# A change to a kernel

A Trainium2 kernel in raw Bass. Each change is traced through the code before it is run; then its result is given, and at the end why.

## The inputs

From the reference program:

~~~python
kernel_name = 'mk_vit_tower_d2_tok_img512_r4_c2bea9'
~~~

The reference program's inputs, by name, type and shape:

~~~text
x: float32 [32, 3, 96, 96]
L0_tok_W_main: float32 [64, 768]
L0_tok_b_main: float32 [64]
L0_tok_W_sx: float32 [16, 768]
L0_tok_b_sx: float32 [16]
L0_tok_W_sy: float32 [16, 768]
L0_tok_b_sy: float32 [16]
L0_tok_ln_g: float32 [128]
L0_tok_ln_b: float32 [128]
L0_attn_Wq: float32 [128, 128]
L0_attn_Wk: float32 [128, 128]
L0_attn_Wv: float32 [128, 128]
L0_attn_Wo: float32 [128, 128]
L0_attn_W1: float32 [512, 128]
L0_attn_b1: float32 [512]
L0_attn_W2: float32 [128, 512]
L0_attn_b2: float32 [128]
L0_attn_g1: float32 [128]
L0_attn_be1: float32 [128]
L0_attn_g2: float32 [128]
L0_attn_be2: float32 [128]
L0_ffn_W1: float32 [128, 128]
L0_ffn_b1: float32 [128]
L0_ffn_W2: float32 [128, 128]
L0_ffn_b2: float32 [128]
L1_attn_K1_w: float32 [128, 128]
L1_attn_K1_b: float32 [128]
L1_attn_Q1_w: float32 [128, 128]
L1_attn_K2_w: float32 [128, 128]
L1_attn_K2_b: float32 [128]
L1_attn_Q2_w: float32 [128, 128]
L1_attn_V_w: float32 [128, 128]
L1_attn_lambda_q1: float32 [8, 1]
L1_attn_lambda_k1: float32 [8, 1]
L1_attn_lambda_q2: float32 [8, 1]
L1_attn_lambda_k2: float32 [8, 1]
L1_attn_gn_w: float32 [128]
L1_attn_gn_b: float32 [128]
L1_attn_out_w: float32 [128, 128]
L1_attn_out_b: float32 [128]
L1_ffn_ln1_g: float32 [128]
L1_ffn_ln1_b: float32 [128]
L1_ffn_wq: float32 [128, 128]
L1_ffn_wk: float32 [128, 128]
L1_ffn_wv: float32 [128, 128]
L1_ffn_wo: float32 [128, 128]
L1_ffn_ln2_g: float32 [128]
L1_ffn_ln2_b: float32 [128]
L1_ffn_wr: float32 [128, 64]
L1_ffn_w1: float32 [64, 128, 512]
L1_ffn_b1: float32 [64, 512]
L1_ffn_w2: float32 [64, 512, 128]
L1_ffn_b2: float32 [64, 128]
~~~

## The kernel

This version passes the check below. Parts that the changes do not touch are left out, as marked.

~~~python
from contextlib import ExitStack
import numpy as np
import concourse.bass as bass
from concourse import mybir
ALU = mybir.AluOpType
ACT = mybir.ActivationFunctionType
F32 = mybir.dt.float32
BF16 = mybir.dt.bfloat16
U32 = mybir.dt.uint32
AX_X = mybir.AxisListType.X
D = 128
H = 8
HD = D // H
QUADS = 4
IMG = 32
CH, PX, GRID = 3, 16, 6
SEQ = GRID * GRID
T = IMG * SEQ
NB = 4
IB = IMG // NB
TB = T // NB
# ... lines 22 to 24 left out
PAIRS = IB // 2
HALF = 64
SROWS = HALF + SEQ
F0 = 512
FC = F0 // D
E, FF = 64, 512
# ... lines 31 to 131 left out
ORDER_FOUND = """
# ... lines 133 to 151 left out
    dif_sums2:3 gn_center:2 moe_qk:1 dif_mix:3 moe_v:0 dif_flip:3 gn_var:2 gn_rstd:2 gn_apply:2 moe_scores:0
    dif_pv:3 dif_out:2 moe_v:1 gn_sum:3 moe_norm_a:2 moe_sums:0 gn_center:3 moe_norm_b:2 moe_scores:1 dif_base:3
    moe_flip:0 gn_var:3 gn_rstd:3 moe_sums:1 moe_pv:0 gn_apply:3 moe_out:0 moe_turn:2 rt_norm_a:0 rt_norm_b:0
    dif_out:3 moe_norm_a:3 moe_flip:1 moe_qk:2 rt_turn:0 moe_pv:1 rt_store:0 moe_norm_b:3 moe_v:2 moe_out:1
    moe_turn:3 rt_norm_a:1 rt_logits:0 rt_gate:0 moe_qk:3 rt_norm_b:1 rt_store:1 moe_scores:2 rt_count:0 rt_gm:0
    rt_turn:1 moe_v:3 moe_sums:2 moe_scores:3 moe_flip:2 moe_sums:3 rt_logits:1 rt_gate:1 moe_pv:2
    moe_out:2 moe_flip:3 rt_norm_a:2 rt_count:1 rt_norm_b:2 moe_pv:3 moe_out:3 rt_gm:1 rt_norm_a:3 rt_turn:2
# ... lines 159 to 166 stand in the diff
        "dif_turn": 1, "dif_qk": 4, "dif_v": 2, "dif_flip": PAIRS, "dif_pv": 1, "gn_sum": 1, "gn_var": 1, "dif_out": 1,
# ... lines 168 to 200 stand in the diff
            return ctx.enter_context(nc.sbuf_tensor(name, shape, dt))
        def sem(name):
            return ctx.enter_context(nc.semaphore(name))
        SC = PAIRS * 2 * SEQ
        scores = ctx.enter_context(nc.psum_tensor("scores", [D, QUADS, 512], F32))
# ... lines 206 to 228 left out
        ex = second.take([2, QUADS, SC])
        probs = second.take([2, QUADS, PAIRS, 2, HALF])
        pT = second.take([2, QUADS, PAIRS, 2, SEQ])
        ctxT = second.take([T])
        second.at = max(second.at, first.at)
        qT = second.take([2, 2, TB])
        kT = second.take([2, TB])
        rot_a = second.take([2, TB])
        rot_b = second.take([2, TB])
# ... lines 238 to 295 left out
        names = """const_in patch_weights_in rows_in weights_in lambdas_in late_in zero_in tok_back v_pads probs_pads scores_zero
            tri_made before_made z_raw z_biased tok_added h_norm var rstd_ready
# ... lines 298 to 304 stand in the diff
        back_in = [sem(f"back_in{b}") for b in range(NB)]
        slots_sent = [sem(f"slots_sent{b}") for b in range(NB)]
        x_in = [sem(f"x_in{b}") for b in range(NB)]
# ... lines 308 to 323 left out
            eng.wait_ge(bank_full[n % 4], n // 4 + 1)
            return banks[n % 4]
# ... lines 326 to 348 stand in the diff
        class Steps:
            def __init__(self, eng, s):
# ... lines 351 to 376 left out
        def _(sp):
# ... lines 378 to 398 left out
            for c in range(len(CHUNKS)):
                at = slice(chunk_at[c], chunk_at[c + 1])
                sp.dma_start(xrows[0:CAP, at, :], xslot.rearrange("(e s) c -> s e c", s=CAP)[:, at, :]).then_inc(rows_here[c], 16)
# ... lines 402 to 411 left out
            for b in range(NB):
                sp.wait_ge(S["final_ready"], b + 1)
                sp.dma_start(out.rearrange("i s c -> (i s) c").rearrange("(n p) c -> p n c", p=TP)[:, TPB * b:TPB * b + TPB, :],
                             tiles(res, b)).then_inc(S["stored"], 16)
            sp.wait_ge(S["stored"], 16 * NB)
        @block.gpsimd
        def _(pool):
# ... lines 419 to 427 left out
            pool.tensor_copy(before16[:, :], const("before", TP)).then_inc(S["before_made"], 1)
            pool.wait_ge(S["before_made"], 1)
            st.link(pool.memset(mid[:, :, :], 0.0))
# ... lines 431 to 441 stand in the diff
                m = mv[:, TPB * b:TPB * b + TPB, 0]
                n = rstd[:, TPB * b:TPB * b + TPB, 2]
                st.step(pool.tensor_scalar(n, m, -1.0, None, ALU.mult))
                st.link(pool.tensor_scalar(r, v, EPS, None, ALU.add))
                st.link(pool.tensor_tensor(r, r, minus_half[0:TP, 0:TPB], ALU.pow))
                if not twice:
                    pool.tensor_tensor(n, n, r, ALU.mult).then_inc(S["rstd_ready"], 1)
                    return
                st.step(pool.tensor_tensor(n, n, r, ALU.mult))
                st.link(pool.tensor_tensor(r2, r, r, ALU.mult))
# ... lines 452 to 459 stand in the diff
                    pool.wait_ge(S["patch_weights_in"], 32)
                    for n, name in enumerate(("L1_attn_K1_b", "L1_attn_K2_b")):
# ... lines 462 to 466 left out
                    for name in ("L0_ffn_W1", "L0_ffn_W2"):
                        w = block_of(name)
# ... lines 469 to 475 stand in the diff
                if stage == "tok_norm_b":
                    pool.wait_ge(S["normed"], normed_count["tok", b])
# ... lines 478 to 480 left out
                    pool.tensor_tensor(tiles(h, b), tiles(h, b), row("L0_tok_ln_b"), ALU.add).then_inc(S["h_norm"], 1)
                if stage == "x2_norm_b":
                    pool.wait_ge(S["normed"], normed_count["x2", b])
                    st.link(pool.tensor_tensor(tiles(norm, b), tiles(norm, b), row("L0_attn_g2"), ALU.mult))
                    pool.tensor_tensor(tiles(norm, b), tiles(norm, b), row("L0_attn_be2"), ALU.add).then_inc(S["x2_ready"], 1)
                if stage in ("mix_base", "dif_base"):
                    pool.wait_ge(S["var"], var_of[name + "_norm_a", b])
                    pool.tensor_tensor(tiles(mid, b), tiles(h, b), row("L0_ffn_b2" if stage[0] == "m" else "L1_attn_out_b"), ALU.add
                                       ).then_inc(S["base_ready"], 1)
# ... lines 490 to 499 left out
                if stage == "rt_count":
                    pool.wait_ge(S["normed"], normed_count["rt", b])
# ... lines 502 to 517 left out
                if stage == "rt_gm":
# ... lines 519 to 522 left out
                    pool.tensor_tensor(gm[:, t, :], oh[:, t, 0, :], oh[:, t, 1, :], ALU.add).then_inc(S["gm_ready"], 1)
                if stage == "rt_store":
                    pool.wait_ge(S["out_added"], out_count["moe_out", b])
# ... lines 526 to 549 stand in the diff
                    st.link(pool.tensor_scalar(gn_s[:, 3, im], gn_s[:, 3, im], EPS, None, ALU.add))
                    st.link(pool.tensor_tensor(gn_s[:, 3, im], gn_s[:, 3, im], minus_half[:, 0:1].broadcast_to([D, IB]), ALU.pow))
                    pool.tensor_scalar(gn_s[:, 3, im], gn_s[:, 3, im], col("L1_attn_gn_w"), 0.0, ALU.mult, ALU.add
                                       ).then_inc(S["gn_ready"], 1)
                if stage == "x1_affine":
                    if b == 0:
                        pool.wait_ge(S["zero_in"], 32)
                    pool.wait_ge(S["normed"], normed_count["x1", b])
                    st.link(pool.tensor_tensor(tiles(mid, b), tiles(norm, b), row("L0_attn_g1"), ALU.mult))
                    st.link(pool.tensor_tensor(tiles(mid, b), tiles(mid, b), row("L0_attn_be1"), ALU.add))
                    pool.tensor_tensor(tiles(mid, b), tiles(mid, b), row("L0_attn_b2"), ALU.add).then_inc(S["affine_ready"], 1)
# ... lines 561 to 567 left out
        def _(pe):
            def mm(o, a, b, start=True, stop=True):
                return nc.tensor.matmul(o, a, b, start=start, stop=stop)
            def turn(stage, b):
# ... lines 572 to 574 left out
                pe.wait_ge(S["normed"], normed_count[stage.split("_")[0], b])
# ... lines 576 to 588 left out
            def values(stage, b, w):
                for half in range(2):
                    job = (stage, b, half)
                    o = fill(pe, job)
                    for i in range(IB // 2):
# ... lines 594 to 600 stand in the diff
                    pe.wait_ge(S["scores_zero"], 1)
                for p in range(PAIRS):
                    for a in range(2):
                        t = SEQ * (2 * p + a)
                        for q in range(QUADS):
# ... lines 606 to 615 stand in the diff
                    for q in range(QUADS):
                        last = nc.tensor.transpose(o[:, SROWS * q:SROWS * (q + 1)],
# ... lines 618 to 627 stand in the diff
                        i = 2 * p + a
                        for q in range(QUADS):
# ... lines 630 to 640 stand in the diff
                    if b == 0:
# ... lines 642 to 658 left out
                elif stage == "rope_qk":
                    pe.wait_ge(S["x_turned"], turned_count["src", b])
                    if b == 0:
                        pe.wait_ge(S["weights_in"], 16)
                    for j, w in enumerate(("L0_attn_Wq", "L0_attn_Wq_rot", "L0_attn_Wk", "L0_attn_Wk_rot")):
                        features((stage, b, j), block_of(w), b)
                elif stage == "rope_v":
                    if b == 0:
# ... lines 667 to 691 stand in the diff
                    pe.wait_ge(S["x_turned"], turned_count["mix", b])
                    if b == 0:
# ... lines 694 to 700 stand in the diff
                    for j, w in enumerate(("L1_attn_Q1_w", "L1_attn_K1_w", "L1_attn_Q2_w", "L1_attn_K2_w")):
                        features((stage, b, j), block_of(w), b)
                elif stage == "dif_v":
# ... lines 704 to 713 stand in the diff
                    pe.wait_ge(S["gn_stat"], gn_n[stage, b])
                    mm(o[:, 0:IB], const("group"), gn_s[:, 0, IB * b:IB * b + IB]).then_inc(filled(job), 1)
                elif stage == "gn_var":
                    job = (stage, b, 0)
                    o = fill(pe, job)
                    pe.wait_ge(S["gn_stat"], gn_n[stage, b])
                    mm(o[:, 0:IB], const("group"), gn_s[:, 2, IB * b:IB * b + IB]).then_inc(filled(job), 1)
                elif stage == "dif_out":
                    pe.wait_ge(S["square_ready"], square_n["gn_apply", b])
                    tokens((stage, b, 0), ctx_tile, [block_of("L1_attn_out_w")])
                elif stage == "moe_qk":
                    pe.wait_ge(S["x_turned"], turned_count["moe", b])
                    for j in range(2):
                        features((stage, b, j), block_of(("L1_ffn_wq", "L1_ffn_wk")[j]), b)
# ... lines 728 to 737 stand in the diff
                        pe.wait_ge(S["before_made"], 1)
                    pe.wait_ge(S["x_turned"], turned_count["rt", b])
                    tokens((stage, b, 0), lambda k, i: x_of(stage, b)[:, TP * i:TP * i + TP], [wr[:, :]], width=E)
                elif stage == "rt_count":
# ... lines 742 to 745 left out
                    for i in range(TPB):
                        to = o[0:TP, E * i:E * i + E]
# ... lines 748 to 752 left out
            def bias_turn(b):
                pe.wait_ge(S["gm_ready"], b + 1)
                if b >= 1:
                    pe.wait_ge(S["gmT_ready"], b)
                for i in range(TPB):
                    last = nc.tensor.transpose(scores[0:E, 3, TP * i:TP * i + TP], gm[:, TPB * b + i, :], const("ident")[0:TP, 0:TP])
                last.then_inc(S["gm_turned"], 1)
            def bias(b, o):
                pe.wait_ge(S["gmT_ready"], b + 1)
                for i in range(TPB):
                    last = mm(o[0:TP, D * i:D * i + D], gmT[:, b, TP * i:TP * i + TP], b2nat[:, :])
                last.then_inc(S["bias_full"], 1)
            def x_turn(e):
                pe.wait_ge(rows_here[chunk_of[e]], 16)
                if e >= 2:
# ... lines 768 to 774 stand in the diff
                pe.wait_ge(S[name], count)
# ... lines 776 to 780 left out
            pe.wait_ge(S["bias_added"], 1)
# ... lines 782 to 784 left out
            for e in range(E + LAG):
# ... lines 786 to 793 left out
                if f >= 0:
                    pe.wait_ge(S["h_full"], f + 1)
                    pe.wait_ge(S["bias_added"], min(f + 2, 3))
# ... lines 797 to 810 left out
                if e == 1:
                    bias(3, scores[:, 3, :])
        @block.scalar
# ... lines 814 to 823 stand in the diff
                    act.wait_ge(S["lam_ready"], 1)
                    go(lambdas[:, 0:2, :], lambdas[:, 0:2, :], ACT.Exp).then_inc(S["lam_ready"], 1)
                if stage == "tok_z":
# ... lines 827 to 830 left out
                    go(zraw[:, tok], o[:, 0:TB]).then_inc(S["z_raw"], 1)
                    go(tokT[:, tok], o[:, 0:TB], ACT.Identity, bias=tok_bias[:, 0:1]).then_inc(S["z_biased"], 1)
                elif stage == "tok_turn":
                    o = read(act, (stage, b, 0))
                    go(tiles(h, b), o[0:TP, 0:TPB * D].rearrange("p (n c) -> p n c", c=D)).then_inc(S["tok_back"], 1)
                elif stage.endswith("_norm_b"):
                    source = {"tok": h, "src": h, "x1": src, "x2": src, "mix": h, "dif": h, "moe": h, "rt": src}[name]
                    dst = {"tok": h, "src": src, "moe": src}.get(name, norm)
                    act.wait_ge(S["rstd_ready"], rstd_count[name, b])
                    for g in range(TPB * b, TPB * b + TPB):
                        last = go(dst[:, g, :], source[:, g, :], ACT.Identity, scale=rstd[:, g, 0:1], bias=rstd[:, g, 2:3])
                    if name == "moe":
                        last.then_inc(S["src_ready"], 1)
                        act.wait_ge(S["src_ready"], b + 1)
# ... lines 845 to 847 left out
                elif stage in ("src_turn", "mix_turn", "dif_turn"):
# ... lines 849 to 854 left out
                    go(dst, u).then_inc(S["x_turned"], 1)
                elif stage in ("x1_turn", "moe_turn", "rt_turn"):
# ... lines 857 to 861 left out
                    if stage == "moe_turn":
                        dst, u = xTp[:, b % 2, 0:IB, 0:SEQ], u.rearrange("p (i s) -> p i s", s=SEQ)
                        go(xTp[:, b % 2, IB, 0:SEQ], o[:, 0:SEQ], ACT.Identity, bias=col(be), scale=col(g))
                    go(dst, u, ACT.Identity, bias=col(be), scale=col(g)).then_inc(S["x_turned"], 1)
                elif stage == "rope_qk":
                    act.wait_ge(S["k_full"], b + 1)
# ... lines 868 to 874 stand in the diff
                        o = read(act, job)
                        i0 = IB // 2 * half
                        for a in range(2):
# ... lines 878 to 881 left out
                            ins_ = go(v5[:, i0 + a:i0 + a + n], o5[:, 0:n])
# ... lines 883 to 889 stand in the diff
                    for j in range(JOBS[stage]):
# ... lines 891 to 893 left out
                        if j % 2 == 0:
                            ins_ = go(qT[:, b % 2, s, :], o[:, 0:TB])
                            ins_.then_inc(S["q_ready"], 1)
                        else:
                            for a in range(2):
                                if stage == "dif_qk":
                                    ins_ = go(kM[:, b % 2, s, a, :], o[:, 0:TB], ACT.Identity, scale=const("parity")[:, a:a + 1],
                                              bias=masked_bias[:, s, a:a + 1])
                                else:
# ... lines 903 to 919 stand in the diff
                elif stage == "gn_center":
                    act.wait_ge(S["gn_centred"], b + 1)
                    go(gn_q[:, b % 2, :], ctxT[:, tok], ACT.Square).then_inc(S["square_ready"], 1)
                elif stage == "gn_apply":
                    act.wait_ge(S["gn_scaled"], b + 1)
                    go(ctxT[:, tok], ctxT[:, tok], ACT.Identity, bias=col("L1_attn_gn_b")).then_inc(S["square_ready"], 1)
                elif stage == "net_in":
                    for m in range(0, FC):
                        job = (stage, b, m)
                        o = read(act, job)
                        go(hid[:, m, b % 2, :], o[:, 0:TB], ACT.Relu, bias=net_bias[:, m:m + 1]).then_inc(S["hid_ready"], 1)
                elif stage == "mix_in":
                    job = (stage, b, 0)
                    o = read(act, job)
                    go(hid[:, 0, b % 2, :], o[:, 0:TB], ACT.Gelu, bias=col("L0_ffn_b1")).then_inc(S["hid_ready"], 1)
                elif stage == "rt_logits":
                    o = read(act, (stage, b, 0))
                    go(tiles(lg, b), o[0:TP, 0:TPB * E].rearrange("p (n e) -> p n e", e=E)).then_inc(S["logits_back"], 1)
                elif stage == "rt_gate":
                    act.wait_ge(S["logits_ready"], b + 1)
                    t = slice(TPB * b, TPB * b + TPB)
                    go(gate[:, t, 2], gate[:, t, 3], ACT.Exp).then_inc(S["gate_exp"], 1)
# ... lines 942 to 949 left out
        def _(dve):
            v = nc.vector
            st = Steps(dve, S["dve_step"])
            v.memset(scores[:, :, :], 0.0).then_inc(S["scores_zero"], 1)
            moments_n = 0
            def moments(b, source):
                nonlocal moments_n
                if moments_n >= 2:
                    dve.wait_ge(S["var"], moments_n - 1)
# ... lines 959 to 964 left out
                    last = v.bn_aggr(mv[:, TPB * b + i, :], stats[:, u, i, :])
# ... lines 966 to 975 stand in the diff
                im = slice(IB * b, IB * b + IB)
                if stage == "tok_norm_a" and b == 1:
                    dve.wait_ge(S["lambdas_in"], 16)
                    st.link(v.tensor_tensor(lambdas[:, 0, :], lambdas[:, 0, :], lambdas[:, 1, :], ALU.mult))
                    v.tensor_tensor(lambdas[:, 1, :], lambdas[:, 2, :], lambdas[:, 3, :], ALU.mult).then_inc(S["lam_ready"], 1)
# ... lines 981 to 993 left out
                elif stage == "tok_norm_a":
                    dve.wait_ge(S["tok_back"], b + 1)
                    moments(b, of(h, b)).then_inc(S["var"], 1)
                elif stage == "src_norm_a":
                    dve.wait_ge(S["h_norm"], b + 1)
                    moments(b, of(h, b)).then_inc(S["var"], 1)
                elif stage == "rope_qk":
                    if b >= 1:
                        dve.wait_ge(S["q_ready"], b)
                        dve.wait_ge(S["k_full"], b)
                    for n in range(2):
                        for dst, table, j in ((rot_a, "cos", 2 * n), (rot_b, "sin", 2 * n + 1)):
                            job = (stage, b, j)
# ... lines 1007 to 1009 left out
                elif stage in ("rope_scores", "dif_scores", "dif_scores2", "moe_scores"):
                    if stage == "dif_scores" and b == 0:
# ... lines 1012 to 1032 stand in the diff
                    if stage == "dif_sums2":
                        st.link(v.reciprocal(s3, s3))
                        s4 = sm[:, u, :].rearrange("p (q i a) -> p q i a", q=QUADS, a=2)
                        l4 = lam[:, :].rearrange("p (q a) -> p q a", a=2).unsqueeze(2).broadcast_to([SROWS, QUADS, PAIRS, 2])
# ... lines 1037 to 1044 stand in the diff
                        e3 = ex[0:SROWS, u, q, :].rearrange("p (a k) -> p a k", k=SEQ)
                        to = e3 if stage[:3] == "dif" else probs[0:SROWS, f % 2, q, :, :, 0:SEQ].rearrange("p a b k -> p (a b) k")
# ... lines 1047 to 1063 stand in the diff
                        dve.wait_ge(S["affine_ready"], b + 1)
                    if name in ("mix", "dif"):
                        dve.wait_ge(S["base_ready"], base_count[name + "_base", b])
                    o = read(dve, job)
                    base = {"rope": src, "net": mid, "mix": mid, "dif": mid, "moe": src}[name]
                    dst = {"rope": src, "net": src, "mix": h, "dif": h, "moe": src}[name]
                    last = v.tensor_tensor(dst[:, t, :], o[0:TP, 0:TPB * D].rearrange("p (n c) -> p n c", c=D), base[:, t, :], ALU.add)
                    last.then_inc(S["out_added"], 1)
                    dve.wait_ge(S["out_added"], out_count[stage, b])
                elif stage in ("x1_norm_a", "x2_norm_a", "rt_norm_a"):
                    moments(b, of(src, b)).then_inc(S["var"], 1)
                elif stage in ("mix_norm_a", "dif_norm_a", "moe_norm_a"):
                    moments(b, of(h, b)).then_inc(S["var"], 1)
                elif stage == "x2_norm_b":
                    dve.wait_ge(S["x2_ready"], b + 1)
                    st.link(v.tensor_tensor(h[:, t, :], h[:, t, :], norm[:, t, :], ALU.add))
                elif stage == "gn_sum":
                    dve.wait_ge(S["ctx_ready"], NB + b + 1)
                    v.tensor_reduce(gn_s[:, 0, im], ctxT[:, tok].rearrange("p (i s) -> p i s", s=SEQ), AX_X, ALU.add
                                    ).then_inc(S["gn_stat"], 1)
                elif stage == "gn_center":
                    c3 = ctxT[:, tok].rearrange("p (i s) -> p i s", s=SEQ)
                    o = read(dve, ("gn_sum", b, 0))
                    v.tensor_scalar(gn_s[:, 1, im], o[:, 0:IB], 1.0 / GSIZE, None, ALU.mult).then_inc(S["gn_mean_back"], 1)
                    dve.wait_ge(S["gn_mean_back"], b + 1)
                    v.tensor_tensor(c3, c3, gn_s[:, 1, im].unsqueeze(2).broadcast_to([D, IB, SEQ]), ALU.subtract
                                    ).then_inc(S["gn_centred"], 1)
                elif stage == "gn_var":
                    dve.wait_ge(S["square_ready"], square_n["gn_center", b])
# ... lines 1093 to 1102 left out
                elif stage == "rt_logits":
# ... lines 1104 to 1107 left out
                    v.tensor_tensor(gate[:, t, 3], top[:, t, 1], top[:, t, 0], ALU.subtract).then_inc(S["logits_ready"], 1)
# ... lines 1109 to 1136 left out
                v.tensor_copy(gmT[:, b, :], scores[0:E, 3, 0:TB]).then_inc(S["gmT_ready"], 1)
# ... lines 1138 to 1157 left out
            for e in range(E + LAG):
                if e + 2 < E:
                    x_in_place(e + 2)
                if e < E and e == chunk_at[chunk_of[e]]:
                    at = slice(e, chunk_at[chunk_of[e] + 1])
# ... lines 1163 to 1197 left out
~~~

## The check

Each version is built for the chip and then run in the instruction-level simulator with its race detector on. The run must end, and the outputs must be finite and agree with the reference within bounds. A version can fail by a data race, a semaphore race, a deadlock, NaN or inf, wrong values, a read of memory that it has not written, or a refusal by the build. The simulator fills memory that was never written with NaN and refuses most reads of bytes that still belong to an earlier tile. The race detector takes semaphore waits and drains, with what follows from them, as order. Queue order serves between TensorE's matmuls and transposes, except in the row-tile case below; on another engine it does not order a compute instruction's write after an earlier compute instruction's read, whatever the distance. It also counts as data races, when nothing orders them, two engines on one PSUM bank and 32-partition quadrant, reads included; two matmuls from different row tiles of one tiling mode into one bank and quadrant; and two Pool instructions in which different Q7 cores both read or both write the same 16 partitions, the cores being counted from each operand's start partition. A wait on an engine's compute instruction covers its earlier compute instructions. Most reads of SBUF or PSUM bytes last written under another tensor's name are refused, padding included.

## Change 1, to the kernel above

~~~diff
--- before.py
+++ after.py
@@ -159,8 +159,10 @@
     rt_logits:2 rt_store:2 rt_gate:2 rt_count:2 rt_norm_b:3 rt_turn:3 rt_gm:2 rt_logits:3 rt_gate:3
     rt_count:3 rt_gm:3 rt_store:3
 """
-def plan():
+ENGINES = ("pe", "act", "dve", "pool")
+def plan(engine):
     return [tuple((w.split(":")[0], int(w.split(":")[1]))) for w in ORDER_FOUND.split()]
+SOFT = ("rope_scores", "dif_scores", "dif_scores2", "moe_scores")
 JOBS = {"tok_z": 1, "tok_shift": 1, "tok_turn": 1,
         "src_turn": 1, "rope_qk": 4, "rope_v": 2, "rope_flip": PAIRS, "rope_pv": 1, "rope_out": 1,
         "x1_turn": 1, "net_in": FC, "net_out": 1, "mix_turn": 1, "mix_in": 1, "mix_out": 1,
@@ -168,33 +170,44 @@
         "moe_turn": 1, "moe_qk": 2, "moe_v": 2, "moe_flip": PAIRS, "moe_pv": 1, "moe_out": 1,
         "rt_turn": 1, "rt_logits": 1, "rt_count": 1}
 def build(nc, ins, out):
-    ORDER = plan()
+    ORDER = {engine: plan(engine) for engine in ENGINES}
     job_number = {}
-    for stage, b in ORDER:
+    for stage, b in ORDER["pe"]:
         for i in range(JOBS.get(stage, 0)):
             job_number[stage, b, i] = len(job_number)
     chunk_of = [c for c, n in enumerate(CHUNKS) for _ in range(n)]
     chunk_at = [sum(CHUNKS[:c]) for c in range(len(CHUNKS) + 1)]
     assert len(chunk_of) == E
-    soft_total = sum(s in ("rope_scores", "dif_scores", "dif_scores2", "moe_scores") for s, _ in ORDER)
+    soft_n = {x: n for n, x in enumerate(x for x in ORDER["dve"] if x[0] in SOFT)}
+    flip_n = {x[0].split("_")[0] + str(x[1]): n for n, x in enumerate(x for x in ORDER["pe"] if x[0].endswith("_flip"))}
     jobs = list(job_number)
     turned_parts = ("src", "x1", "mix", "dif", "moe", "rt")
     normed_parts = ("tok", "x2") + turned_parts
     out_count_stages = ("rope_out", "net_out", "mix_out", "dif_out", "moe_out")
-    def counts(names):
-        found = {}
-        for stage, b in ORDER:
-            if stage in names:
-                found[stage, b] = len(found) + 1
+    def counts(engine, steps):
+        found, total = {}, 0
+        for stage, b in ORDER[engine]:
+            if stage in steps:
+                total += steps[stage]
+                found[stage, b] = total
         return found
-    normed_count = {(s.split("_")[0], b): n for (s, b), n in counts([p + "_norm_b" for p in normed_parts]).items()}
-    turned_count = {(s.split("_")[0], b): n for (s, b), n in counts([p + "_turn" for p in turned_parts]).items()}
-    rstd_count = {(s.split("_")[0], b): n for (s, b), n in counts({s for s, _ in ORDER if s.endswith("norm_a")}).items()}
-    out_count = counts(out_count_stages)
-    base_count = counts(("mix_base", "dif_base"))
-    var_of = counts({s for s, _ in ORDER if s.endswith("norm_a")})
-    square_n = counts(("gn_center", "gn_apply"))
-    gn_n = counts(("gn_sum", "gn_var"))
+    def by_part(engine, names):
+        return {(s.split("_")[0], b): n for (s, b), n in counts(engine, dict.fromkeys(names, 1)).items()}
+    norm_a = [p + "_norm_a" for p in normed_parts]
+    normed_count = by_part("act", [p + "_norm_b" for p in normed_parts])
+    turned_count = by_part("act", [p + "_turn" for p in turned_parts])
+    rstd_count = by_part("pool", norm_a)
+    var_of = counts("dve", dict.fromkeys(norm_a, 1))
+    out_count = counts("dve", dict.fromkeys(out_count_stages, 1))
+    base_count = counts("pool", {"mix_base": 1, "dif_base": 1})
+    square_n = counts("act", {"gn_center": 1, "gn_apply": 1})
+    gn_n = counts("dve", {"gn_sum": 1, "gn_var": 1})
+    k_count = counts("act", {"rope_qk": 2, "dif_qk": 4, "moe_qk": 2})
+    q_count = counts("act", {"dif_qk": 2, "moe_qk": 1})
+    v_count = counts("act", {"rope_v": 4, "dif_v": 4, "moe_v": 4})
+    hid_count = counts("act", {"net_in": FC, "mix_in": 1})
+    ctx_count = counts("act", {"rope_pv": 1, "dif_pv": 1, "moe_pv": 1})
+    probs_count = counts("pool", {"rope_sums": 1, "moe_sums": 1})
     ctx = ExitStack()
     with ctx:
         def sb(name, shape, dt=F32):
@@ -298,7 +311,7 @@
             normed x_turned rot_parts q_ready k_full k_ready v_ready s_full exp_in exp_done sums_ready
             probs_ready map_scaled ctx_ready gn_stat gn_back gn_ready out_added affine_ready hid_ready
             mask_ready logits_ready picked run_ready slot_ready gate_in blank_made blank_sent put_ready xe_ready h_in h_full y_full ys_ready
-            x2_ready base_ready h_summed src_ready stored gm_ready gm_turned gmT_ready bias_full bias_added lam_ready square_ready pT_ready gn_mean_back gn_centred
+            x2_ready base_ready h_summed src_ready stored rope_q_ready mixed gm_ready gm_turned gmT_ready bias_full bias_added lam_ready square_ready pT_ready gn_mean_back gn_centred
             gn_scaled half_scaled logits_back placed gate_exp dve_step pool_step final_ready
            """.split()
         S = {n: sem(n) for n in names}
@@ -326,23 +339,22 @@
         def taken(job):
             stage, b, i = job
             part = stage.split("_")[0]
-            at = {"rope": 0, "dif": 1, "moe": 2}.get(part, 0) * NB + b
             if stage.endswith("_turn") and part in turned_parts:
                 return "x_turned", turned_count[part, b]
             if stage in ("rope_v", "dif_v", "moe_v"):
-                return "v_ready", 4 * at + 2 * i + 2
+                return "v_ready", v_count[stage, b] - 4 + 2 * i + 2
             if stage in ("rope_flip", "dif_flip", "moe_flip"):
-                return "pT_ready", PAIRS * at + i + 1
+                return "pT_ready", PAIRS * flip_n[part + str(b)] + i + 1
             if stage in ("rope_pv", "dif_pv", "moe_pv"):
-                return "ctx_ready", at + 1
+                return "ctx_ready", ctx_count[stage, b]
             if stage in out_count_stages:
                 return "out_added", out_count[stage, b]
             return {
                 "tok_z": ("z_biased", b + 1), "tok_shift": ("tok_added", b + 1), "tok_turn": ("tok_back", b + 1),
                 "rope_qk": ("rot_parts", 4 * b + i + 1),
-                "net_in": ("hid_ready", FC * b + i + 1), "mix_in": ("hid_ready", FC * NB + b + 1),
-                "dif_qk": ("k_ready", 2 * NB + 4 * b + i + 1) if i % 2 else ("q_ready", NB + 2 * b + i // 2 + 1),
-                "moe_qk": ("k_ready", 6 * NB + 2 * b + 2) if i % 2 else ("q_ready", 3 * NB + b + 1),
+                "net_in": ("hid_ready", hid_count["net_in", b] - FC + i + 1), "mix_in": ("hid_ready", hid_count["mix_in", b]),
+                "dif_qk": ("k_ready", k_count["dif_qk", b] - 4 + i + 1) if i % 2 else ("q_ready", q_count["dif_qk", b] - 2 + i // 2 + 1),
+                "moe_qk": ("k_ready", k_count["moe_qk", b]) if i % 2 else ("q_ready", q_count["moe_qk", b]),
                 "gn_sum": ("gn_mean_back", b + 1), "gn_var": ("gn_back", b + 1),
                 "rt_logits": ("logits_back", b + 1), "rt_count": ("placed", b + 1),
             }[stage]
@@ -431,11 +443,8 @@
             for k in range(2):
                 pool.dma_start(ytok.rearrange("(k p n) c -> k p (n c)", k=2, p=TP)[k], mid[:, :, :].rearrange("p n c -> p (n c)")
                                ).then_inc(S["zero_in"], 16)
-            var_n = 0
-            def rsqrt(b, twice=False):
-                nonlocal var_n
-                var_n += 1
-                pool.wait_ge(S["var"], var_n)
+            def rsqrt(stage, b, twice=False):
+                pool.wait_ge(S["var"], var_of[stage, b])
                 v = mv[:, TPB * b:TPB * b + TPB, 1]
                 r = rstd[:, TPB * b:TPB * b + TPB, 0]
                 r2 = rstd[:, TPB * b:TPB * b + TPB, 1]
@@ -452,8 +461,7 @@
                 st.link(pool.tensor_tensor(r2, r2, v, ALU.mult))
                 st.link(pool.tensor_scalar(r2, r2, EPS, None, ALU.add))
                 pool.tensor_tensor(r2, r2, minus_half[0:TP, 0:TPB], ALU.pow).then_inc(S["rstd_ready"], 1)
-            sums_n = flips = 0
-            for stage, b in ORDER:
+            for stage, b in ORDER["pool"]:
                 name = stage.split("_")[0]
                 tok = slice(TB * b, TB * b + TB)
                 if stage == "rope_v" and b == 0:
@@ -469,7 +477,7 @@
                         pool.affine_select(out=w, in_=w, compare_op=ALU.is_ge, fill=0.0, base=0, pattern=[[1, D]],
                                            channel_multiplier=-1).then_inc(S["tri_made"], 1)
                 if stage.endswith("norm_a"):
-                    rsqrt(b, twice=stage.startswith("moe"))
+                    rsqrt(stage, b, twice=stage.startswith("moe"))
                 if stage == "tok_norm_a" and b == NB - 1:
                     pool.wait_ge(S["z_biased"], NB)
                     pool.memset(probs[:, :, :, :, :, SEQ:HALF], 0.0).then_inc(S["probs_pads"], 1)
@@ -526,24 +534,24 @@
                     pool.tensor_tensor(tiles(h, b), tiles(h, b), tiles(src, b), ALU.add).then_inc(S["h_summed"], 1)
                 if stage == "rope_qk":
                     pool.wait_ge(S["rot_parts"], 4 * b + 2)
-                    pool.tensor_tensor(qT[:, b % 2, 0, :], rot_a[:, 0, :], rot_b[:, 0, :], ALU.add).then_inc(S["q_ready"], 1)
+                    pool.tensor_tensor(qT[:, b % 2, 0, :], rot_a[:, 0, :], rot_b[:, 0, :], ALU.add).then_inc(S["rope_q_ready"], 1)
                     pool.wait_ge(S["rot_parts"], 4 * b + 4)
                     pool.tensor_tensor(kT[:, b % 2, :], rot_a[:, 1, :], rot_b[:, 1, :], ALU.add).then_inc(S["k_full"], 1)
                 if stage in ("rope_sums", "moe_sums", "dif_sums", "dif_sums2"):
-                    if sums_n == 0:
+                    n = soft_n[stage.replace("sums", "scores"), b]
+                    f = flip_n[name + str(b)]
+                    if n == 0:
                         pool.wait_ge(S["probs_pads"], 1)
-                    pool.wait_ge(S["sums_ready"], sums_n + 1)
-                    if stage[:3] != "dif" and flips >= 2:
-                        pool.wait_ge(S["pT_ready"], PAIRS * (flips - 1))
-                    s = sums_n % 2
+                    pool.wait_ge(S["sums_ready"], n + 1)
+                    if stage[:3] != "dif" and f >= 2:
+                        pool.wait_ge(S["pT_ready"], PAIRS * (f - 1))
+                    s = n % 2
                     for q in range(QUADS // 2):
                         e3 = ex[0:SROWS, s, q, :].rearrange("p (a k) -> p a k", k=SEQ)
-                        to = e3 if stage[:3] == "dif" else probs[0:SROWS, flips % 2, q, :, :, 0:SEQ].rearrange("p a b k -> p (a b) k")
+                        to = e3 if stage[:3] == "dif" else probs[0:SROWS, f % 2, q, :, :, 0:SEQ].rearrange("p a b k -> p (a b) k")
                         last = pool.tensor_tensor(
                             to, e3, sm[:, s, 2 * PAIRS * q:2 * PAIRS * (q + 1)].unsqueeze(2).broadcast_to([SROWS, 2 * PAIRS, SEQ]), ALU.mult)
                     last.then_inc(S["map_scaled" if stage[:3] == "dif" else "probs_ready"], 1)
-                    sums_n += 1
-                    flips += stage != "dif_sums"
                 if stage == "gn_rstd":
                     pool.wait_ge(S["gn_back"], b + 1)
                     im = slice(IB * b, IB * b + IB)
@@ -594,7 +602,8 @@
                         at = IB // 2 * half + i
                         last = mm(o[:, D * i:D * i + D], xTp[:, b % 2, at:at + 2, :].rearrange("p i s -> p (i s)"), w)
                     last.then_inc(filled(job), 1)
-            def score(n, b, s):
+            def score(stage, b, s):
+                n = soft_n[stage, b]
                 if n >= 1:
                     pe.wait_ge(S["exp_in"], n)
                 else:
@@ -606,10 +615,14 @@
                             last = mm(scores[HALF * a:HALF * a + SEQ, q, 2 * SEQ * p:2 * SEQ * (p + 1)],
                                       qT[32 * q:32 * q + 32, b % 2, s, t:t + SEQ], kM[32 * q:32 * q + 32, b % 2, s, :, t:t + SEQ])
                 last.then_inc(S["s_full"], 1)
-            def flip(stage, b, n):
-                pe.wait_ge(S["probs_ready"], n + 1)
-                if not stage.startswith("dif"):
-                    pe.wait_ge(S["half_scaled"], n + 1 if n < NB else n + NB + 1)
+            def flip(stage, b):
+                name = stage.split("_")[0]
+                n = flip_n[name + str(b)]
+                if name == "dif":
+                    pe.wait_ge(S["mixed"], b + 1)
+                else:
+                    pe.wait_ge(S["probs_ready"], probs_count[name + "_sums", b])
+                    pe.wait_ge(S["half_scaled"], soft_n[name + "_scores", b] + 1)
                 for p in range(PAIRS):
                     job = (stage, b, p)
                     o = fill(pe, job)
@@ -618,10 +631,12 @@
                                                    probs[0:SROWS, n % 2, q, p, :, :].rearrange("p a k -> p (a k)"),
                                                    const("ident")[0:SROWS, 0:SROWS])
                     last.then_inc(filled(job), 1)
-            def weigh(stage, b, n):
+            def weigh(stage, b):
                 job = (stage, b, 0)
                 o = fill(pe, job)
-                pe.wait_ge(S["v_ready"], 4 * (n + 1))
+                name = stage.split("_")[0]
+                n = flip_n[name + str(b)]
+                pe.wait_ge(S["v_ready"], v_count[name + "_v", b])
                 pe.wait_ge(S["pT_ready"], PAIRS * (n + 1))
                 for p in range(PAIRS):
                     for a in range(2):
@@ -630,11 +645,8 @@
                             last = mm(o[32 * q:32 * q + 32, SEQ * i:SEQ * i + SEQ], vd[:, b % 2, i, 32 * q:32 * q + 32],
                                       pT[:, n % 2, q, p, a, :])
                 last.then_inc(filled(job), 1)
-            score_n = 0
-            flip_n = 0
-            pv_n = 0
             pe.wait_ge(S["const_in"], 16)
-            for stage, b in ORDER:
+            for stage, b in ORDER["pe"]:
                 def ctx_tile(k, i):
                     return ctxT[:, TB * b + TP * i:TB * b + TP * i + TP]
                 if stage == "tok_z":
@@ -667,25 +679,22 @@
                         pe.wait_ge(S["v_pads"], 1)
                     values(stage, b, block_of("L0_attn_Wv"))
                 elif stage == "rope_scores":
-                    pe.wait_ge(S["q_ready"], b + 1)
-                    pe.wait_ge(S["k_ready"], 2 * (b + 1))
-                    score(score_n, b, 0)
-                    score_n += 1
+                    pe.wait_ge(S["rope_q_ready"], b + 1)
+                    pe.wait_ge(S["k_ready"], k_count["rope_qk", b])
+                    score(stage, b, 0)
                 elif stage in ("rope_flip", "dif_flip", "moe_flip"):
-                    flip(stage, b, flip_n)
-                    flip_n += 1
+                    flip(stage, b)
                 elif stage in ("rope_pv", "dif_pv", "moe_pv"):
-                    weigh(stage, b, pv_n)
-                    pv_n += 1
+                    weigh(stage, b)
                 elif stage in ("rope_out", "moe_out"):
-                    pe.wait_ge(S["ctx_ready"], NB * (2 if stage == "moe_out" else 0) + b + 1)
+                    pe.wait_ge(S["ctx_ready"], ctx_count[stage.replace("out", "pv"), b])
                     tokens((stage, b, 0), ctx_tile, [block_of("L0_attn_Wo") if stage == "rope_out" else block_of("L1_ffn_wo")])
                 elif stage == "net_in":
                     pe.wait_ge(S["x_turned"], turned_count["x1", b])
                     for m in range(FC):
                         features((stage, b, m), block_of("L0_attn_W1", m), b)
                 elif stage == "net_out":
-                    pe.wait_ge(S["hid_ready"], 4 * (b + 1))
+                    pe.wait_ge(S["hid_ready"], hid_count["net_in", b])
                     tokens((stage, b, 0), lambda k, i: hid[:, k, b % 2, TP * i:TP * i + TP],
                            [block_of("L0_attn_W2", m) for m in range(FC)])
                 elif stage == "mix_in":
@@ -694,7 +703,7 @@
                         pe.wait_ge(S["tri_made"], 2)
                     features((stage, b, 0), block_of("L0_ffn_W1"), b)
                 elif stage == "mix_out":
-                    pe.wait_ge(S["hid_ready"], 4 * NB + b + 1)
+                    pe.wait_ge(S["hid_ready"], hid_count["mix_in", b])
                     tokens((stage, b, 0), lambda k, i: hid[:, 0, b % 2, TP * i:TP * i + TP], [block_of("L0_ffn_W2")])
                 elif stage == "dif_qk":
                     pe.wait_ge(S["x_turned"], turned_count["dif", b])
@@ -704,10 +713,9 @@
                     values(stage, b, block_of("L1_attn_V_w"))
                 elif stage in ("dif_scores", "dif_scores2"):
                     s = int(stage == "dif_scores2")
-                    pe.wait_ge(S["q_ready"], NB + 2 * b + s + 1)
-                    pe.wait_ge(S["k_ready"], 2 * NB + 4 * b + 2 * s + 2)
-                    score(score_n, b, s)
-                    score_n += 1
+                    pe.wait_ge(S["q_ready"], q_count["dif_qk", b] - 2 + s + 1)
+                    pe.wait_ge(S["k_ready"], k_count["dif_qk", b] - 4 + 2 * s + 2)
+                    score(stage, b, s)
                 elif stage == "gn_sum":
                     job = (stage, b, 0)
                     o = fill(pe, job)
@@ -728,10 +736,9 @@
                 elif stage == "moe_v":
                     values(stage, b, block_of("L1_ffn_wv"))
                 elif stage == "moe_scores":
-                    pe.wait_ge(S["q_ready"], 3 * NB + b + 1)
-                    pe.wait_ge(S["k_ready"], 6 * NB + 2 * (b + 1))
-                    score(score_n, b, 0)
-                    score_n += 1
+                    pe.wait_ge(S["q_ready"], q_count["moe_qk", b])
+                    pe.wait_ge(S["k_ready"], k_count["moe_qk", b])
+                    score(stage, b, 0)
                 elif stage == "rt_logits":
                     if b == 0:
                         pe.wait_ge(S["late_in"], 48)
@@ -768,7 +775,7 @@
                     pe.wait_ge(S["xe_ready"], e - 1)
                 nc.tensor.transpose(banks[2 + e % 2][:, 0:CAP], xrows[0:CAP, e, 0:D], const("ident")[0:CAP, 0:CAP]
                                     ).then_inc(bank_full[2 + e % 2], 1)
-            pe.wait_ge(S["exp_in"], soft_total)
+            pe.wait_ge(S["exp_in"], len(soft_n))
             for b in range(4):
                 jobs_left = [n for n in range(len(jobs)) if n % 4 == b]
                 name, count = taken(jobs[jobs_left[-1]])
@@ -814,10 +821,7 @@
         def _(act):
             def go(o, i, f=ACT.Copy, **kw):
                 return nc.scalar.activation(o, i, f, **kw)
-            flip_n = 0
-            soft_n = 0
-            v_n = 0
-            for stage, b in ORDER:
+            for stage, b in ORDER["act"]:
                 name = stage.split("_")[0]
                 tok = slice(TB * b, TB * b + TB)
                 if stage == "rope_v" and b == NB - 1:
@@ -868,7 +872,7 @@
                     for a in range(2):
                         go(kM[:, b % 2, 0, a, :], kT[:, b % 2, :], ACT.Identity, scale=const("parity")[:, a:a + 1]).then_inc(S["k_ready"], 1)
                 elif stage in ("rope_v", "dif_v", "moe_v"):
-                    if v_n == 0:
+                    if stage == "rope_v" and b == 0:
                         act.wait_ge(S["v_pads"], 1)
                     for half in range(2):
                         job = (stage, b, half)
@@ -883,7 +887,6 @@
                             if a and half:
                                 ins_ = go(v5[:, 0], o5[:, n])
                             ins_.then_inc(S["v_ready"], 1)
-                            v_n += 1
                 elif stage in ("dif_qk", "moe_qk"):
                     if stage == "dif_qk" and b == 0:
                         act.wait_ge(S["mask_ready"], 4)
@@ -903,17 +906,16 @@
                                     ins_ = go(kM[:, b % 2, s, a, :], o[:, 0:TB], ACT.Identity, scale=const("parity")[:, a:a + 1])
                                 ins_.then_inc(S["k_ready"], 1)
                 elif stage in ("rope_scores", "dif_scores", "dif_scores2", "moe_scores"):
-                    act.wait_ge(S["exp_in"], soft_n + 1)
-                    v = ex[0:SROWS, soft_n % 2, :, :]
+                    n = soft_n[stage, b]
+                    act.wait_ge(S["exp_in"], n + 1)
+                    v = ex[0:SROWS, n % 2, :, :]
                     go(v, v, ACT.Exp, scale=HD ** -0.5).then_inc(S["exp_done"], 1)
-                    soft_n += 1
                 elif stage in ("rope_flip", "dif_flip", "moe_flip"):
                     for p in range(PAIRS):
                         job = (stage, b, p)
                         o = read(act, job)
                         both = bass.AP(o[:, :].tensor, o[:, :].offset, [list(o[:, :].ap[0]), [SROWS, QUADS], [HALF, 2], [1, SEQ]])
-                        go(pT[:, flip_n % 2, :, p, :, :], both).then_inc(S["pT_ready"], 1)
-                    flip_n += 1
+                        go(pT[:, flip_n[name + str(b)] % 2, :, p, :, :], both).then_inc(S["pT_ready"], 1)
                 elif stage in ("rope_pv", "dif_pv", "moe_pv"):
                     o = read(act, (stage, b, 0))
                     go(ctxT[:, tok], o[:, 0:TB]).then_inc(S["ctx_ready"], 1)
@@ -966,10 +968,8 @@
                 return last
             def of(t, b):
                 return lambda i: t[:, TPB * b + i, :]
-            soft_n = 0
-            sums_n = 0
-            flip_of = list(range(NB)) + [NB + b for b in range(NB) for _ in range(2)] + list(range(2 * NB, 3 * NB))
-            for stage, b in ORDER:
+            softs = list(soft_n)
+            for stage, b in ORDER["dve"]:
                 tok = slice(TB * b, TB * b + TB)
                 name = stage.split("_")[0]
                 t = slice(TPB * b, TPB * b + TPB)
@@ -1012,21 +1012,26 @@
                         dve.wait_ge(S["lam_ready"], 2)
                         st.link(v.tensor_tensor(lam[:, :], lambdas[:, 0, :], lambdas[:, 1, :], ALU.subtract))
                         st.link(v.tensor_scalar(lam[:, :], lam[:, :], 0.2, None, ALU.add))
-                    u = soft_n % 2
-                    dve.wait_ge(S["s_full"], soft_n + 1)
+                    n = soft_n[stage, b]
+                    u = n % 2
+                    dve.wait_ge(S["s_full"], n + 1)
                     sc = scores[0:SROWS, :, 0:SC].rearrange("p q (a k) -> p q a k", k=SEQ)
                     m3 = mx[:, u, :].rearrange("p (q a) -> p q a", q=QUADS)
                     st.link(v.tensor_reduce(m3, sc, AX_X, ALU.max))
-                    if soft_n >= 2:
-                        dve.wait_ge(S["probs_ready"], flip_of[soft_n - 2] + 1)
-                        dve.wait_ge(S["half_scaled"], soft_n - 1)
+                    if n >= 2:
+                        last_stage, last_b = softs[n - 2]
+                        if last_stage.startswith("dif"):
+                            dve.wait_ge(S["mixed"], last_b + 1)
+                        else:
+                            dve.wait_ge(S["probs_ready"], probs_count[last_stage.replace("scores", "sums"), last_b])
+                            dve.wait_ge(S["half_scaled"], n - 1)
                     e4 = ex[0:SROWS, u, :, :].rearrange("p q (a k) -> p q a k", k=SEQ)
                     v.tensor_tensor(e4, sc, m3.unsqueeze(3).broadcast_to([SROWS, QUADS, 2 * PAIRS, SEQ]), ALU.subtract
                                     ).then_inc(S["exp_in"], 1)
-                    soft_n += 1
                 elif stage in ("rope_sums", "dif_sums", "dif_sums2", "moe_sums"):
-                    u = sums_n % 2
-                    dve.wait_ge(S["exp_done"], sums_n + 1)
+                    n = soft_n[stage.replace("sums", "scores"), b]
+                    u = n % 2
+                    dve.wait_ge(S["exp_done"], n + 1)
                     e4 = ex[0:SROWS, u, :, :].rearrange("p q (a k) -> p q a k", k=SEQ)
                     s3 = sm[:, u, :].rearrange("p (q a) -> p q a", q=QUADS)
                     st.link(v.tensor_reduce(s3, e4, AX_X, ALU.add))
@@ -1037,8 +1042,8 @@
                         v.tensor_tensor(s4, s4, l4, ALU.mult).then_inc(S["sums_ready"], 1)
                     else:
                         v.reciprocal(s3, s3).then_inc(S["sums_ready"], 1)
-                    dve.wait_ge(S["sums_ready"], sums_n + 1)
-                    f = flip_of[sums_n]
+                    dve.wait_ge(S["sums_ready"], n + 1)
+                    f = flip_n[name + str(b)]
                     if stage[:3] != "dif" and f >= 2:
                         dve.wait_ge(S["pT_ready"], PAIRS * (f - 1))
                     for q in range(QUADS // 2, QUADS):
@@ -1047,17 +1052,18 @@
                         last = v.tensor_tensor(
                             to, e3, sm[:, u, 2 * PAIRS * q:2 * PAIRS * (q + 1)].unsqueeze(2).broadcast_to([SROWS, 2 * PAIRS, SEQ]), ALU.mult)
                     last.then_inc(S["half_scaled"], 1)
-                    sums_n += 1
                 elif stage == "dif_mix":
-                    f = NB + b
+                    f = flip_n["dif" + str(b)]
+                    u = soft_n["dif_scores", b] % 2
                     dve.wait_ge(S["map_scaled"], 2 * (b + 1))
-                    dve.wait_ge(S["half_scaled"], sums_n)
-                    dve.wait_ge(S["pT_ready"], PAIRS * (f - 1))
+                    dve.wait_ge(S["half_scaled"], soft_n["dif_scores2", b] + 1)
+                    if f >= 2:
+                        dve.wait_ge(S["pT_ready"], PAIRS * (f - 1))
                     for q in range(QUADS):
                         last = v.tensor_tensor(probs[0:SROWS, f % 2, q, :, :, 0:SEQ].rearrange("p a b k -> p (a b) k"),
-                                               ex[0:SROWS, 0, q, :].rearrange("p (a k) -> p a k", k=SEQ),
-                                               ex[0:SROWS, 1, q, :].rearrange("p (a k) -> p a k", k=SEQ), ALU.subtract)
-                    last.then_inc(S["probs_ready"], 1)
+                                               ex[0:SROWS, u, q, :].rearrange("p (a k) -> p a k", k=SEQ),
+                                               ex[0:SROWS, 1 - u, q, :].rearrange("p (a k) -> p a k", k=SEQ), ALU.subtract)
+                    last.then_inc(S["mixed"], 1)
                 elif stage in ("rope_out", "net_out", "mix_out", "dif_out", "moe_out"):
                     job = (stage, b, 0)
                     if stage == "net_out":
~~~

### Trace

**Step 1. Hunks in order.**
- `plan(engine)`, `ENGINES`, `SOFT`: one order per engine; the body ignores `engine`.
- `build`: `soft_n`, `flip_n`, `counts(engine, steps)` and new tables (`k_count`, `q_count`, `v_count`, `hid_count`, `ctx_count`, `probs_count`).
- `names`: semaphores `rope_q_ready` and `mixed` added.
- `taken`: bank release counts from the tables.
- Pool `rsqrt`: waits `var_of[stage, b]`.
- Pool `rope_qk`: the q sum increments `rope_q_ready`, no longer `q_ready`.
- Pool sums: `n`, `f` from tables; slots of `ex`, `sm`, `probs`.
- PE: `score`, `flip`, `weigh` lose counters; `rope_scores` waits `rope_q_ready`; dif flips wait `mixed`.
- PE end: `len(soft_n)`.
- ACT: `v_n`, `soft_n`, `flip_n` counters replaced.
- DVE: scores, sums, `dif_mix`; `mixed` replaces `probs_ready` there.

**Step 2. Tables against the old constants.** Every engine receives the same list, so only arithmetic matters. IB = 32/4 = 8, PAIRS = 4, NB = 4. The old `flip_of` fixes the soft order: rope 0..3 at n = 0..3, dif pairs at 4..11, moe at 12..15. `flip_n` gives rope 0..3, dif 4..7, moe 8..11. `len(soft_n)` = 16. `v_count` for dif b=0 is 20; the old value was 4*(4+1) = 20. `k_count["dif_qk", 0] - 4 + i + 1` with i=1 is 12-4+2 = 10; old 2*4+0+1+1 = 10. `k_count["moe_qk", 0]` is 8+16+2 = 26; old 6*4+2 = 26. `hid_count["mix_in", 0]` = 17, as before. The tables reproduce the old numbers wherever the semaphore kept its incrementers.

**Step 3. Counts whose semaphore changed.** `q_count = counts("act", {"dif_qk": 2, "moe_qk": 1})` drops the NB rope counts. dif b=0 s=0 waits 2-2+0+1 = 1; moe b=0 waits 8+1 = 9. The old values were 5 and 13, so both are lower by exactly 4, which fits a `q_ready` that only ACT increments. `probs_count`: rope 1..4, moe 5..8, Pool being its sole incrementer now. That agrees with the removal from `dif_mix`.

**Step 4. Does `mixed` cover slot reuse in DVE scores?** For n=4, `softs[2]` is rope 2: `probs_ready` >= 3 and `half_scaled` >= 3. For n=6, `softs[4]` is `dif_scores` 0: `mixed` >= 1. `dif_mix` read both halves of `ex` after `map_scaled` >= 2 and `half_scaled` >= 6, so `mixed` covers Pool's and DVE's scaling and the mix reads. For n=12, `softs[10]` is dif 3: `mixed` >= 4. For n=14, `softs[12]` is moe 0: `probs_ready` >= 5, `half_scaled` >= 13. The reuse is ordered.

**Step 5. Flip and mix.** `flip` for moe 0 waits `half_scaled` >= 13; old n=8 gave 8+4+1 = 13. In `dif_mix`, u = 4 % 2 = 0 for b=0 and (4+2b) % 2 = 0 throughout, so the sign of the subtraction stays: map 1 minus map 2. `flip` for dif waits `mixed` >= b+1, incremented on the last of four DVE products, and a wait on an engine's compute instruction covers its earlier compute instructions. No fault here.

**Step 6. Who still waits on `q_ready`?** Pool's line is now `pool.tensor_tensor(qT[:, b % 2, 0, :], ...).then_inc(S["rope_q_ready"], 1)`. PE's `rope_scores` follows with `pe.wait_ge(S["rope_q_ready"], b + 1)`. The DVE branch `rope_qk` lies in no hunk and still reads:

`if b >= 1:`
`    dve.wait_ge(S["q_ready"], b)`
`    dve.wait_ge(S["k_full"], b)`

This wait protects `rot_a` and `rot_b`, which are single buffers over b, from being rewritten before Pool has read them for q. Question: what can raise `q_ready` to 1 now? The printed incrementer left is ACT's `ins_.then_inc(S["q_ready"], 1)` in the branch `stage in ("dif_qk", "moe_qk")`. Any further hidden incrementer would have broken the old exact counts of NB + 2b.

**Step 7. Could ACT's `dif_qk:0` come before DVE's `rope_qk:1`?** The order lines for it are left out, so the question is settled from the passing code. There, `dve.wait_ge(S["q_ready"], b)` meant Pool's b increments; had ACT been able to increment `q_ready` before that wait, different increments could have met it, which the check calls a semaphore race. The old `2 * NB + 4 * b + ...` thresholds on `k_ready` likewise count all eight rope increments ahead of dif ones on ACT. So in the common order `rope_qk:1` stands before `dif_qk:0`, on ACT too.

**Step 8. The trip b=1 by hand.**
- b=0: DVE skips the waits and makes `rot_parts` 4. Pool waits 2, increments `rope_q_ready` to 1, waits 4, increments `k_full` to 1. ACT passes `k_full` >= 1. `q_ready` stays 0.
- b=1, DVE: waits `q_ready` >= 1 and stops, holding every later DVE instruction.
- b=1, Pool: waits `rot_parts` >= 4*1+2 = 6; the value is 4, and the missing increments are behind the DVE wait.
- b=1, ACT: waits `k_full` >= 2; the value is 1, and Pool supplies the second only after `rot_parts` 8.
- ACT's `dif_qk:0`, the only source of `q_ready`, is queued behind that `k_full` wait.

The cycle is DVE on ACT, ACT on Pool, Pool on DVE. Each of these engines runs its program in order, so no schedule breaks it.

**Step 9. Remaining places.** `rsqrt(stage, b, ...)` is called only for stages ending in `norm_a`, and `normed_parts` holds all eight prefixes, so `var_of` has each key. ACT's `v_pads` wait now sits on `rope_v` b=0, the first value stage by the old `at` numbering. `flip_n[name + str(b)]` has keys such as `rope0`, and all sums and flip stages carry those prefixes. No name looks undefined in the printed lines. Two more semaphores are declared; the Trainium skill gives 256 per NeuronCore, and the full list is partly left out, so that total is not formed.

**Step 10. Weighing.** The renumbering and `mixed` agree with the old counts. Splitting `rope_q_ready` off leaves DVE's wait on `q_ready` at `rope_qk` b=1 without a supplier that can run. This is certain on every schedule and comes early in the run. The forecast is that the engines wait on each other for ever.

Verdict before the run: it deadlocks (chance of passing: 3 in 100).

### Result

The version deadlocked.

~~~text
DeadlockException: Deadlock detected!
simulate(): machine quiescent with 26 timeline(s) still parked — deadlock:
  core 0 I-1295: parked on SemWait { wait: SyncWait { sync_type: semaphore, id: 125, ant_name: Some("rot_parts"), wait_mode: sem_ge_imm, wait_value: Some(5), wait_reg: None }, receive_overhead_ns: 12 }
  core 0 I-305: parked on SemWait { wait: SyncWait { sync_type: semaphore, id: 125, ant_name: Some("rot_parts"), wait_mode: sem_ge_imm, wait_value: Some(6), wait_reg: None }, receive_overhead_ns: 35 }
  core 0 I-4259: parked on SemWait { wait: SyncWait { sync_type: semaphore, id: 127, ant_name: Some("k_full"), wait_mode: sem_ge_imm, wait_value: Some(2), wait_reg: None }, receive_overhead_ns: 8 }
[cut]
~~~

## Trying a fix

Steps 6 and 8 found this fault: DVE's `rope_qk` wait on `q_ready` at b=1 has no supplier. The message shows the rest parked behind it: `rot_parts` at 5 and 6, `k_full` at 2; the list is cut before DVE's own line. DVE must wait on `rope_q_ready`, which Pool now increments.

~~~diff
--- before.py
+++ after.py
@@ -1000,5 +1000,5 @@
                 elif stage == "rope_qk":
                     if b >= 1:
-                        dve.wait_ge(S["q_ready"], b)
+                        dve.wait_ge(S["rope_q_ready"], b)
                         dve.wait_ge(S["k_full"], b)
                     for n in range(2):
~~~

Pool raises `rope_q_ready` to b after reading the q halves of `rot_a` and `rot_b`, so the DVE wait gets back the count and the order it had, and the cycle is gone. The recomputed tables equal the old counts, and `mixed` covers the reuse of `ex`. What remains is a left-out line that still waits on `q_ready` or `probs_ready` with an old count, or a race that the early stop hid; both look less likely than a pass. Chance of passing: 85 in 100.

The patched version passed the check.

The pass confirms the cure: DVE again waits for Pool's b rope increments, with no added order and nothing given up. It was not run on a chip. "has no supplier" is too strong: ACT's `dif_qk`/`moe_qk` branch raises `q_ready`, but too late. "The message shows the rest parked" is too wide: the printed part shows three of 26 parked timelines. "The recomputed tables equal the old counts" is false for `q_count` (`dif_qk:0`, map 0: 1 for 5) and `probs_count` (`moe_sums:0`: 5 for 9), whose semaphores lost incrementers.

## Why change 1 failed

The deciding rule comes from the code: a wait needs an increment that can still run. Before the change, Pool's b increments of `q_ready` met DVE's wait and kept `rot_a` and `rot_b` until Pool had read their q halves. The Trainium skill's page on debugging hangs counts an unsatisfiable semaphore wait as a usual cause of a kernel hang, so a chip would hang too (not run).

The trace in hindsight. Step 6 decided it, by asking who still waits on `q_ready`, and step 8 followed it through the trip b=1; PE's parked wait for 5 was not traced. Step 7, that `rope_qk:1` stands before `dif_qk:0`, was inferred from old thresholds because those order lines are left out; the parked `k_full` wait agrees with it. Its argument from the semaphore race is too strong: an ACT increment ordered after the Pool increments that DVE's wait counted would have been no race. Step 6's claim of no hidden incrementer was also inference, and the deadlock supports it. Step 5 calls the four DVE operations of `dif_mix` products, but they are subtractions (`ALU.subtract`); the order that it found is not affected. Step 8 calls ACT's `dif_qk:0` the only source of `q_ready`; the later `dif_qk` stages and `moe_qk` raise it too, and on ACT they also stand behind the parked wait. The pass of the patched version settles, for the simulator, the renumbered counts, `mixed` and the build with two more semaphores.

To carry over. When an increment is moved from one semaphore to a new one, list every wait on the old name, those outside the diff included, and check that each still has an increment that can run before it.
